# A change to a kernel

A Trainium2 kernel in raw Bass. Each change is traced through the code before it is run; then its result is given, and at the end why.

## The inputs

From the reference program:

~~~python
kernel_name = 'mk_seq_preln_d1_jaxref_r8_2e1bd5'
_drawn_inputs = setup_inputs
def setup_inputs(seed: int=0):
    np.random.seed(seed)
    _w = jnp.asarray
    def _L0_attn_setup():
        import math
        import jax, jax.numpy as jnp
        import numpy as np
        H = 16
        EPS = 1e-06
        def _rmsnorm(x, w):
            xf = x.astype(jnp.float32)
            y = xf * jax.lax.rsqrt(jnp.mean(xf * xf, axis=-1, keepdims=True) + EPS)
            return (y * w).astype(x.dtype)
        key = jax.random.key(seed)
        ks = jax.random.split(key, 4)
        B, S, D = (4, 192, 256)
        return {'x': jax.random.normal(ks[0], (B, S, D), jnp.float32), 'w_qkv': jax.random.normal(ks[1], (D, 3 * D), jnp.float32) * (1.0 / math.sqrt(D)), 'b_qkv': jnp.zeros((3 * D,), jnp.float32), 'q_ln_w': jnp.ones((D,), jnp.float32), 'k_ln_w': jnp.ones((D,), jnp.float32), 'w_out': jax.random.normal(ks[2], (D, D), jnp.float32) * (1.0 / math.sqrt(D)), 'b_out': jnp.zeros((D,), jnp.float32)}
    _L0_attn_in = _L0_attn_setup()
    def _L0_ffn_setup():
        import jax, jax.numpy as jnp
        import numpy as np
        HIDDEN = 256
        INTER = 688
        LUT_SIZE = 16
        def _ghost_linear(x, idx, lut):
            w = lut[idx]
            return jnp.einsum('bsh,oh->bso', x, w)
        key = jax.random.key(seed)
        k_x, k_lut, k_g, k_u, k_d = jax.random.split(key, 5)
        x = jax.random.normal(k_x, (2, 512, HIDDEN), dtype=jnp.float32)
        lut = jax.random.normal(k_lut, (LUT_SIZE,), dtype=jnp.float32) * 0.02
        gate_idx = jax.random.randint(k_g, (INTER, HIDDEN), 0, LUT_SIZE, dtype=jnp.int32)
        up_idx = jax.random.randint(k_u, (INTER, HIDDEN), 0, LUT_SIZE, dtype=jnp.int32)
        down_idx = jax.random.randint(k_d, (HIDDEN, INTER), 0, LUT_SIZE, dtype=jnp.int32)
        return {'x': x, 'lut': lut, 'gate_idx': gate_idx, 'up_idx': up_idx, 'down_idx': down_idx}
    _L0_ffn_in = _L0_ffn_setup()
    _d = {'L0_attn_x': _L0_attn_in['x'], 'L0_attn_w_qkv': _L0_attn_in['w_qkv'], 'L0_attn_b_qkv': _L0_attn_in['b_qkv'], 'L0_attn_q_ln_w': _L0_attn_in['q_ln_w'], 'L0_attn_k_ln_w': _L0_attn_in['k_ln_w'], 'L0_attn_w_out': _L0_attn_in['w_out'], 'L0_attn_b_out': _L0_attn_in['b_out'], 'L0_ffn_lut': _L0_ffn_in['lut'], 'L0_ffn_gate_idx': _L0_ffn_in['gate_idx'], 'L0_ffn_up_idx': _L0_ffn_in['up_idx'], 'L0_ffn_down_idx': _L0_ffn_in['down_idx']}
    _x0 = _d['L0_attn_x']
    _d['L0_attn_x'] = jax.random.normal(jax.random.fold_in(jax.random.key(seed), 1), (4, 1024, 256), dtype=_x0.dtype)
    del _x0
    return _d
def setup_inputs(seed=0):
    import zlib
    import numpy as np
    out = dict(_drawn_inputs(seed))
    spreads = {'L0_attn_b_qkv': (0.0, 0.1),
     'L0_attn_q_ln_w': (1.0, 0.6),
     'L0_attn_k_ln_w': (1.0, 0.587),
     'L0_attn_b_out': (0.0, 0.1)}
    factors = {}
    for name, (base, spread) in spreads.items():
        noise = np.random.default_rng([zlib.crc32(name.encode()), seed]).standard_normal(out[name].shape)
        drawn = base * np.exp(spread * noise) if base else spread * noise
        out[name] = jnp.asarray(drawn.astype(out[name].dtype))
    for name, factor in factors.items():
        out[name] = (out[name] * factor).astype(out[name].dtype)
    return out
~~~

## The kernel

This version passes the check below. Parts that the changes do not touch are left out, as marked.

~~~python
from contextlib import ExitStack
import concourse.bass as bass
from concourse import mybir
F32 = mybir.dt.float32
F32R = mybir.dt.float32r
BF16 = mybir.dt.bfloat16
F16 = mybir.dt.float16
I32 = mybir.dt.int32
ALU = mybir.AluOpType
ACT = mybir.ActivationFunctionType
AX_X = mybir.AxisListType.X
P = 128
BANK = 512
MASKED = -1.0e30
LEAST = -3.0e38
LIFT = 256.0
STEP = 4096.0
class Tally:
    def __init__(self, eng):
        self.eng, self.seen = eng, {}
    def __call__(self, sem, by=1):
        name = sem.name
        self.seen[name] = (sem, self.seen.get(name, (sem, 0))[1] + by)
        return self.seen[name][1]
    def count(self, sem):
        return self.seen.get(sem.name, (sem, 0))[1]
    def settle(self):
        self.eng.drain()
        for sem, n in self.seen.values():
            self.eng.sem_inc(sem, -n)
        self.seen = {}
def layer_kernel(nc, x, w_qkv, b_qkv, q_ln_w, k_ln_w, w_out, b_out, lut, gate_idx, up_idx, down_idx, out):
    B, S, D = x.shape
    H = 16
    HD = D // H
    INTER = gate_idx.shape[0]
    NLUT = lut.shape[0]
    KD = D // P
    RT = S // P
    GH = 4
    NG = H // GH
    QC = 256
    NQC = S // QC
    NTERM = 3
    Q_PART = [0, 1, 0]
    K_PART = [0, 0, 1]
    KROWS = NTERM * HD
    NSHIFT = 2
    SROWS = KROWS + NSHIFT
    HALF = P // 2
    HP = GH // 2
    STACK_DMAS = 2 * 2 * NTERM
    OC = (INTER + P - 1) // P
    FULL = (OC - 1) * P
    LAST = INTER - FULL
    HALF_P = P // 2
# ... lines 57 to 59 left out
    WEND = DOWN0 + OC * D
    NCH = 9
    LUTB = NCH // (B - 1)
    LW = 4 * ((WEND + 4 * NCH - 1) // (4 * NCH))
    WCOLS = NCH * LW
    WROOM = NCH * BANK
    assert S == 4 * D and NCH % (B - 1) == 0 and RT == 8 and KD == 2 and D == 256
    def gate_at(k, oc):
        return GATE0 + (k * OC + oc) * P
    def up_at(k, oc):
        return UP0 + k * FULL + oc * P
    CH = 512
    NCHUNK = B * S // CH
    STATS_AT = {OC - 4: (0,), OC - 3: (1,), OC - 2: (2, 3)}
    TC = CH // P
    UNITS = [(qc, kt) for qc in range(NQC) for kt in range(2 * qc + 2)]
    NU = len(UNITS)
    CHUNK_END = {UNITS.index((qc, 2 * qc + 1)): qc for qc in range(NQC)}
    def is_diag(l):
        qc, kt = UNITS[l]
        return kt >= 2 * qc
    def width(l):
        qc, kt = UNITS[l]
        return P if kt == 2 * qc + 1 else QC
    FILLS = [
        [(4, 0, 512, 0, False)],
        [(5, 0, 512, 0, False)],
        [(6, 0, 512, 0, False)],
        [(7, 0, 512, 0, False)],
        [(0, 0, 128, 0, True), (2, 0, 384, 128, True)],
        [(3, 0, 512, 0, True)],
# ... lines 91 to 94 left out
    NF = len(FILLS) * HP
    FILL_LEAD = 6
    def fill_unit(group, f):
        return NU * (group - 1) - FILL_LEAD + f * NU // NF
    def fills_of(u, nxt):
        groups = range(1, NG + 2 if nxt else NG)
        return [(g, f) for g in groups for f in range(NF) if fill_unit(g, f) == u]
    EARLY = [f for f in range(NF) if fill_unit(1, f) < 0]
    CUT_UNIT = NU - FILL_LEAD - 1
    STEPS = []
# ... lines 105 to 109 left out
    STATS_UNITS = [2, 3, 4, 5]
    EARLY_V = 2
    LUT_UNITS = [l for l in range(NU) if not is_diag((l + 1) % NU)]
    assert len(LUT_UNITS) * NG == NLUT * LUTB
    TAIL = [("C", NG - 1, NQC - 1), ("OT", 3), ("OP", 6), ("OP", 7)]
    def place_jobs(carry, nxt):
# ... lines 116 to 126 left out
        if nxt:
            free = [u for u in range(STATS_UNITS[-1] + 2, 3 * NU - FILL_LEAD - 7) if not jobs[u]]
            for u, step in zip(free, STEPS, strict=False):
                jobs[u] += step
            assert len(free) >= len(STEPS)
# ... lines 132 to 146 left out
    NO_BANK = ("R", "S", "FN", "W")
    NRING = 3
    def turns(uses):
        return {use: i % NRING for i, use in enumerate(uses)}
    def pair_uses(g, f):
        return [("fill", g, f, par) for par in range(2)]
    def unit_uses(u, carry, nxt):
        fills = [pair_uses(g, f) for g, f in fills_of(u, nxt)]
        jobs = [job for job in place_jobs(carry, nxt)[u] if job[0] not in NO_BANK]
        return sum(fills[:1], []) + jobs + sum(fills[1:], [])
    START_TURNS = turns(sum([pair_uses(0, f) for f in range(NF)], []) + [("N", 0)] + [("V", t) for t in range(EARLY_V)]
                        + sum([pair_uses(1, f) for f in EARLY], []))
    BODY_TURNS = {(carry, nxt): turns([use for u in range(NG * NU) for use in unit_uses(u, carry, nxt)] + TAIL)
                  for carry, nxt in ((False, True), (True, True), (True, False))}
    with ExitStack() as ctx:
        def sb(name, shape, dt=F32):
            return ctx.enter_context(nc.sbuf_tensor(name, shape, dt))
        def sem(name):
            return ctx.enter_context(nc.semaphore(name))
# ... lines 166 to 174 left out
        lut_sb = sb("lut_sb", [P, NLUT])
        xin = sb("xin", [P, RT, D])
        xn = sb("xn", [P, 2, D])
        xnT = sb("xnT", [P, KD, S])
# ... lines 179 to 208 left out
        with ExitStack() as attention:
            def sba(name, shape, dt=F32):
                return attention.enter_context(nc.sbuf_tensor(name, shape, dt))
# ... lines 212 to 217 left out
            qs.append(sba(f"qs{NG - 1}", [P, HP, S], F16))
            ks_all = sba("ks", [P, NG, HP, S], F16)
            ks = [ks_all[:, g, :, :] for g in range(NG)]
        whi = sb("whi", [P, WROOM], F32R)
        wlo = sb("wlo", [P, WROOM], F32R)
        hhi = sb("hhi", [P, OC, CH], F32R)
        hlo = sb("hlo", [P, OC - 1, CH], F32R)
        parts_dram = nc.dram_tensor("parts_scratch", (2, 4, P, S), F16, kind="Internal").ap()
        x2_dram = nc.dram_tensor("x2_scratch", (B * S, D), F32, kind="Internal").ap()
        sc = ctx.enter_context(nc.psum_tensor("sc", [P, 2, GH, QC], F32))
        mx = ctx.enter_context(nc.psum_tensor("mx", [P, 2, BANK], F32))
        ov = ctx.enter_context(nc.psum_tensor("ov", [P, BANK], F32))
        ms = ctx.enter_context(nc.psum_tensor("ms", [P, BANK], F32))
        scf = sc[:].rearrange("p a h q -> p (a h q)")
        PROLOGUE = [ms[:, :]] + [scf[:, BANK * i:BANK * (i + 1)] for i in range(3)]
        RING = [ms[:, :], mx[:, 0, :], mx[:, 1, :]]
        class Banks:
            def __init__(self):
                self.turn, self.turns = 0, None
            def of(self, *use):
                if self.turns is None:
                    k = self.turn % len(PROLOGUE)
                    self.turn += 1
                    return k, PROLOGUE[k]
                k = self.turns[use]
                return k, RING[k]
        bias_in, consts_in, x_in = sem("bias_in"), sem("consts_in"), sem("x_in")
        weights_in, wout_in = sem("weights_in"), sem("wout_in")
        bias_cut_ready, bias_placed, made = sem("bias_cut_ready"), sem("bias_placed"), sem("made")
        vaug_made = sem("vaug_made")
        idx_in, idx_read, idx_padded = sem("idx_in"), sem("idx_read"), sem("idx_padded")
        idx_cast, idx_bank, idx_bank_free = sem("idx_cast"), sem("idx_bank"), sem("idx_bank_free")
        xin_used = sem("xin_used")
        xn_ready, xn_free = sem("xn_ready"), sem("xn_free")
        bank_free = [sem(f"bank_free{i}") for i in range(4)]
        misc_act, misc_dve = sem("misc_act"), sem("misc_dve")
        var_ready, rstd_ready = sem("var_ready"), sem("rstd_ready")
        ss_ready, rs_ready, qkn_ready = sem("ss_ready"), sem("rs_ready"), sem("qkn_ready")
        p1_ready, steps_made, scale_ready = sem("p1_ready"), sem("steps_made"), sem("scale_ready")
        parts_ready, parts_stored = sem("parts_ready"), sem("parts_stored")
        stack_ready = [sem(f"stack_ready{g}") for g in range(NG)]
        stack_free = sem("stack_free")
        fill_ready = sem("fill_ready")
        mcut_ready, mcutT_ready = sem("mcut_ready"), sem("mcutT_ready")
        shift_ready = sem("shift_ready")
        sc_ready = sem("sc_ready")
        exp_done, exp_diag, masked = sem("exp_done"), sem("exp_diag"), sem("masked")
        av_done, oT_ready = sem("av_done"), sem("oT_ready")
        xres_in = [sem("xres_in0"), sem("xres_in1")]
        x2_ready = sem("x2_ready")
        x2_stored = [sem("x2_stored0"), sem("x2_stored1")]
        picked_ready, picked_free, lut_done = sem("picked_ready"), sem("picked_free"), sem("lut_done")
        dve_self, pool_self = sem("dve_self"), sem("pool_self")
# ... lines 271 to 277 left out
        f_stored = [sem("f_stored0"), sem("f_stored1")]
        x_rows = x.rearrange("b (t p) d -> b p t d", p=P)
        x_flat = x.rearrange("b s d -> (b s) d")
        out_flat = out.rearrange("b s d -> (b s) d")
        x2f = xin[:, :, :].rearrange("p (c t) d -> p c t d", c=2)
        silu = probs[:, :, :, :].rearrange("p a h q -> p a (h q)")[:, :, 0:CH]
        hf = xnT[:, :, 0:CH]
        yt = x2t
        xnf = [xnT[:, t // 2, S // 2 + t % 2 * D:S // 2 + (t % 2 + 1) * D] for t in range(TC)]
        idx_i = wlook[:, :].bitcast(I32)
        idx_gu = idx_i[:, 0:2 * OC * D].rearrange("p (g c d) -> p g c d", g=2, c=OC)
        idx_down = idx_i[:, 2 * OC * D:2 * OC * D + KD * INTER].rearrange("p (h n) -> p h n", h=KD)
        idx_gub = probs[:, :, :, :].rearrange("p a h q -> p (a h q)").bitcast(BF16)[:, 0:2 * OC * D].rearrange("p (g c d) -> p g c d", g=2, c=OC)
        idx_downb = attn[:, :, :].rearrange("p t d -> p (t d)").bitcast(BF16)[:, 0:KD * INTER].rearrange("p (h n) -> p h n", h=KD)
        IDX_BANKS = []
        for i in range(2):
            for k in range(KD):
                to = [(gate_at(k, 0), 0, INTER)] if i == 0 else [(up_at(k, 0), 0, FULL), (gate_at(k, OC - 1) + HALF_P, FULL, LAST)]
                IDX_BANKS.append(((0,), P, to, [idx_gub[0:min(P, INTER - c * P), i, c, k * P:(k + 1) * P] for c in range(OC)]))
        for c0, c1 in ((0, 4), (4, OC - 1), (OC - 1, OC)):
            rows = min(P, INTER - c0 * P)
            IDX_BANKS.append(((0,) if rows == P else (0, HALF_P), rows, [(DOWN0 + c0 * D, 0, (c1 - c0) * D)],
                              [idx_downb[:, h, c * P:c * P + rows] for c in range(c0, c1) for h in range(KD)]))
        bias_row = attn[0:3, 0:4, :].rearrange("p a d -> p (a d)")
        bias_rest = attn[0:3, 4:8, :].rearrange("p a d -> p (a d)")
        bias_cut = parts[0:3, :, :, :].rearrange("p i a s -> p (i a s)").bitcast(BF16)[:, 0:3 * 4 * D].rearrange("p (i c) -> p i c", i=3)
        GB = [scf[:, 0:BANK], scf[:, BANK:2 * BANK]]
        UB = [scf[:, 2 * BANK:3 * BANK], scf[:, 3 * BANK:4 * BANK]]
        YB = [mx[:, 0, :], mx[:, 1, :]]
        TB = [ov[:, :], ms[:, :]]
        block = ctx.enter_context(nc.Block())
        @block.sync
        def _(sp):
            n = Tally(sp)
            sp.dma_start(xin[:, :, :], x_rows[0]).then_inc(x_in, 16)
            sp.dma_start(bias_row[:, 0:3 * D], b_qkv.partition_broadcast(3)).then_inc(bias_in, 16)
            sp.dma_start(bias_row[:, 3 * D:], b_out.partition_broadcast(3)).then_inc(bias_in, 16)
            sp.dma_start(wqkv[:, :, :], w_qkv.rearrange("(k p) n -> p k n", p=P)).then_inc(weights_in, 16)
            sp.dma_start(lnw[:, 0:D], q_ln_w.partition_broadcast(P)).then_inc(consts_in, 16)
            sp.dma_start(lnw[:, D:], k_ln_w.partition_broadcast(P)).then_inc(consts_in, 16)
            sp.wait_ge(bias_cut_ready, 1)
            for i in range(3):
                sp.dma_start(bias[i:i + 1, :], bias_cut[i:i + 1, i, :]).then_inc(bias_placed, 16)
            sp.dma_start(wout[:, :, :], w_out.rearrange("(k p) n -> p k n", p=P)).then_inc(wout_in, 16)
            sp.dma_start(lut_sb[:, :], lut.partition_broadcast(P)).then_inc(consts_in, 16)
            def parts_out(quarters):
                for i in quarters:
                    sp.wait_ge(parts_ready, n(parts_ready))
                    cols = slice(i * S // 4, (i + 1) * S // 4)
                    sp.dma_start(parts_dram[:, :, :, cols].rearrange("i a p s -> p i a s"),
                                 parts[:, :, :, cols]).then_inc(parts_stored, 16)
                if 3 in quarters:
                    sp.wait_ge(parts_stored, n(parts_stored, 4 * 16))
            def stack(g):
                p0 = (g % 2) * (GH * HD)
                for dst, half, terms in ((qs[g], g // 2, Q_PART), (ks[g], 2 + g // 2, K_PART)):
                    for j, part in enumerate(terms):
                        heads = parts_dram[part, half, p0:p0 + GH * HD, :].rearrange("(h e d) s -> e d h s", e=2, d=HD)
                        for par in range(2):
                            r = HALF * par + HD * j
                            sp.dma_start(dst[r:r + HD, :, :], heads[par]).then_inc(stack_ready[g], 16)
            def shift(g):
                sp.wait_ge(mcutT_ready, n(mcutT_ready))
                for i in range(NSHIFT):
                    for par in range(2):
                        r, c = HALF * par + KROWS + i, GH * RT * i + HP * RT * par
                        sp.dma_start(qs[g][r:r + 1, :, :].rearrange("p h (t n) -> p (h t) n", n=P),
                                     mcutT[c:c + HP * RT, :]).then_inc(shift_ready, 16)
            def x2_out(r0, t):
                sp.wait_ge(x2_ready, n(x2_ready))
                sp.dma_start(x2_dram[bass.ds(r0 + t * P, P), :], x2t[:, t % 2, :]).then_inc(x2_stored[t % 2], 16)
            sp.sem_inc(stack_free, 1)
            parts_out(range(4))
            sp.wait_ge(steps_made, 1)
            for g in range(NG - 1):
                stack(g)
            shift(0)
            def body(b, carry, nxt):
                if nxt:
                    sp.wait_ge(xin_used, n(xin_used))
                    sp.dma_start(xin[:, :, :], x_rows[b + 1]).then_inc(x_in, 16)
                else:
                    sp.wait_ge(xin_used, n(xin_used))
# ... lines 361 to 395 left out
            n.settle()
            body(0, False, True)
            with sp.Fori(1, B - 1) as b:
                body(b, True, True)
            body(B - 1, True, False)
            def ffn_pair(i, more):
                for c in range(2):
                    r0 = (2 * i + c) * CH
                    for t in range(TC):
                        sp.wait_ge(f_out_ready, n(f_out_ready))
                        sp.dma_start(out_flat[bass.ds(r0 + t * P, P), :], yt[:, t % 2, :]).then_inc(f_stored[t % 2], 16)
                    if more:
                        sp.wait_ge(f_x2_used, n(f_x2_used))
                        sp.dma_start(x2f[:, c], x2_dram[bass.ds(r0 + 2 * CH, CH), :].rearrange("(t p) d -> p t d", p=P)
                                     ).then_inc(f_x2_in[c], 16)
                n.settle()
            with sp.Fori(0, NCHUNK // 2 - 1) as i:
                ffn_pair(i, True)
            ffn_pair(NCHUNK // 2 - 1, False)
        @block.gpsimd
        def _(pool):
            n = Tally(pool)
            nc.gpsimd.memset(ident[:, :], 0.0).then_inc(pool_self, 1)
            pool.wait_ge(pool_self, 1)
            nc.gpsimd.affine_select(out=ident[:, :], in_=ident[:, :], compare_op=ALU.not_equal, fill=1.0, base=0,
                                    pattern=[[-1, P]], channel_multiplier=1).then_inc(pool_self, 1)
            pool.wait_ge(pool_self, 2)
            nc.gpsimd.tensor_copy(identb[:, :], ident[:, :])
            nc.gpsimd.tensor_copy(identh[:, :], ident[:, :])
            nc.gpsimd.memset(causal[:, :], 0.0).then_inc(pool_self, 1)
            pool.wait_ge(pool_self, 3)
            tri = causal[:, BANK - P:]
            nc.gpsimd.affine_select(out=tri, in_=tri, compare_op=ALU.is_ge, fill=MASKED, base=0,
                                    pattern=[[-1, P]], channel_multiplier=1)
            nc.gpsimd.memset(minus_half[:, :], -0.5)
            pool.drain().then_inc(made, 1)
            def roots_of_rows(m):
                pool.wait_ge(var_ready, n(var_ready))
                nc.gpsimd.tensor_tensor(rstd[:, 0:m], var[:, 0:m], minus_half[:, 0:m], ALU.pow).then_inc(rstd_ready, 1)
            def roots_of_qk(t):
                pool.wait_ge(ss_ready, n(ss_ready))
                nc.gpsimd.tensor_scalar(sse[:, t % 2, :], ss[:, t % 2, :], D * 1e-6, None, ALU.add).then_inc(pool_self, 1)
                pool.wait_ge(pool_self, n(pool_self))
                nc.gpsimd.tensor_tensor(rs[:, t % 2, :], sse[:, t % 2, :], minus_half[:, 0:2],
                                        ALU.pow).then_inc(rs_ready, 1)
            pool.sem_inc(pool_self, -3)
            nc.gpsimd.memset(vaug[:, :, :, :].rearrange("p t h c -> p (t h c)"), 0.0).then_inc(pool_self, 1)
            pool.wait_ge(pool_self, n(pool_self))
            nc.gpsimd.memset(vaug[:, :, :, HD:HD + 1], 1.0).then_inc(vaug_made, 1)
            roots_of_rows(RT)
            nc.gpsimd.memset(ks_all[:, :, :, :].rearrange("p g h s -> p (g h s)"), STEP).then_inc(steps_made, 1)
            for step in STEPS:
                for kind, t in step:
                    if kind == "K":
                        roots_of_qk(t)
            pool.wait_ge(idx_read, 1)
            nc.gpsimd.memset(wlook[:, :], 0.0)
            n.settle()
            def body(b, carry, nxt):
                jobs = place_jobs(carry, nxt)
                step = 0
                for u in range(NG * NU):
                    l = u % NU
                    if is_diag(l):
                        pool.wait_ge(exp_diag, n(exp_diag))
                        p = probs[:, u % 2, :, 0:P]
                        nc.gpsimd.affine_select(out=p, in_=p, compare_op=ALU.is_ge, fill=0.0, base=0,
                                                pattern=[[0, GH], [1, P]], channel_multiplier=-1).then_inc(masked, 1)
                    for job in jobs.get(u - 1, []):
                        if job[0] == "K":
                            roots_of_qk(job[1])
                    if nxt and u == STATS_UNITS[-1] + 1:
                        roots_of_rows(RT)
                    if ("S", 0) in jobs.get(u - 1, []):
                        roots_of_rows(TC)
                    if nxt and l in LUT_UNITS:
                        i = step % LUTB
                        pool.wait_ge(picked_ready, n(picked_ready))
                        w = wlook[:, bass.ds((b * LUTB + i) * LW, LW)]
                        nc.gpsimd.tensor_tensor(w, w, picked[:, step % 2, 0:LW], ALU.add).then_inc(picked_free, 1)
                        step += 1
                n.settle()
            body(0, False, True)
            with pool.Fori(1, B - 1) as b:
                body(b, True, True)
            pool.drain().then_inc(lut_done, 1)
            body(B - 1, True, False)
            with pool.Fori(0, NCHUNK // 2 - 1) as i:
                roots_of_rows(TC)
# ... lines 485 to 488 left out
        def _(act):
            n = Tally(act)
            def x_part(t):
                act.wait_ge(misc_act, n(misc_act))
                k, m = banks.of("X", t)
                nc.scalar.copy(xnT[:, :, t * P:(t + 1) * P],
                               m[:, 0:D].rearrange("p (k r) -> p k r", k=KD)).then_inc(bank_free[k], 1)
            def v_part(t):
                act.wait_ge(misc_act, n(misc_act))
                k, m = banks.of("V", t)
                nc.scalar.copy(vaug[:, t, :, 0:HD],
                               m[:, 0:D].rearrange("p (h c) -> p h c", h=H)).then_inc(bank_free[k], 1)
            def qk_part(i, t):
                act.wait_ge(misc_act, n(misc_act))
                k, m = banks.of("QK"[i], t)
                nc.scalar.copy(qkraw[:, t % 2, i * D:(i + 1) * D], m[:, 0:D])
                last = nc.scalar.activation(sqj[:, i, :], m[:, 0:D], ACT.Square, accum_out=ss[:, t % 2, i:i + 1])
                if i == 0:
                    last.then_inc(bank_free[k], 1)
                else:
                    last.then_inc(ss_ready, 1)
                    act.drain().then_inc(bank_free[k], 1)
            def t_part(t):
                act.wait_ge(misc_act, n(misc_act))
                k, m = banks.of("T", t)
                nc.scalar.copy(parts[:, 0, :, t * P:(t + 1) * P],
                               m.rearrange("p (a r) -> p a r", a=4)).then_inc(p1_ready, 1)
            banks = Banks()
            full = (OC - 1) * P
            for i, src in enumerate((gate_idx, up_idx)):
                act.dma_start(idx_gu[:, i, 0:OC - 1, :], src[0:full, :].rearrange("(c p) d -> p c d", p=P)).then_inc(idx_in, 16)
                act.dma_start(idx_gu[0:LAST, i, OC - 1, :], src[full:, :]).then_inc(idx_in, 16)
            act.dma_start(idx_down[:, :, :], down_idx.rearrange("(h p) n -> p h n", p=P)).then_inc(idx_in, 16)
            act.wait_ge(made, 1)
            for step in STEPS:
                for kind, t in step:
                    if kind == "X":
                        x_part(t)
                    elif kind in "QK":
                        qk_part("QK".index(kind), t)
                    elif kind == "T":
                        t_part(t)
            act.wait_ge(idx_in, 5 * 16)
            act.wait_ge(idx_padded, 1)
            for i in range(2):
                nc.scalar.copy(idx_gub[:, i, 0:OC - 1, :], idx_gu[:, i, 0:OC - 1, :])
                nc.scalar.copy(idx_gub[0:LAST, i, OC - 1, :], idx_gu[0:LAST, i, OC - 1, :])
            nc.scalar.copy(idx_downb[:, :, :], idx_down[:, :, :]).then_inc(idx_cast, 1)
            for seq, (parts0, rows, to, _) in enumerate(IDX_BANKS):
                act.wait_ge(idx_bank, seq + 1)
                for p0 in parts0:
                    for c0, at, cols in to:
                        last = nc.scalar.copy(idxT[p0:p0 + rows, c0:c0 + cols],
                                              PROLOGUE[seq % 4].bitcast(BF16)[p0:p0 + rows, at:at + cols])
                last.then_inc(idx_bank_free, 1)
            act.wait_ge(vaug_made, 1)
            banks.turns = START_TURNS
            for t in range(EARLY_V):
                v_part(t)
            act.wait_ge(scale_ready, 1)
            n.settle()
            def x_high(c, p, bank):
                nc.scalar.copy(xTh[:, c, :, 2 * p * P:2 * (p + 1) * P].rearrange("p k (t r) -> p t k r", t=2),
                               bank.rearrange("p (t k r) -> p t k r", t=2, k=KD)).then_inc(f_xhi_ready, 1)
            def body(b, carry, nxt):
                jobs = place_jobs(carry, nxt)
                banks.turns = BODY_TURNS[carry, nxt]
                def out_chunk(u):
                    act.wait_ge(av_done, u + 1)
                    c = u // NU * NQC + CHUNK_END[u % NU]
                    nc.scalar.copy(oT[:, c % 2, :], ov[:, 0:QC]).then_inc(oT_ready, 1)
                def job_part(job):
                    kind = job[0]
                    if kind == "V":
                        v_part(job[1])
                    elif kind == "X":
                        x_part(job[1])
                    elif kind in "QK":
                        qk_part("QK".index(kind), job[1])
                    elif kind == "T":
                        t_part(job[1])
                    elif kind == "FT":
                        act.wait_ge(misc_act, n(misc_act))
                        x_high(0, job[1], banks.of(*job)[1])
                    elif kind == "W":
                        cols = slice(job[1] * LW, (job[1] + 1) * LW)
                        nc.scalar.copy(whi[:, cols], wlook[:, cols]).then_inc(f_w_hi, 1)
                    elif kind == "OT":
                        act.wait_ge(misc_act, n(misc_act))
                        k, m = banks.of(*job)
                        nc.scalar.copy(attnT[:, :, :, :].rearrange("p t k r -> p (t k r)"), m).then_inc(bank_free[k], 1)
                for u in range(NG * NU):
                    l = u % NU
                    if u >= 2:
                        if (l - 2) % NU in CHUNK_END:
                            out_chunk(u - 2)
                        act.wait_ge(av_done, u - 1)
                    n(av_done)
                    act.wait_ge(sc_ready, n(sc_ready))
                    w = width(l)
                    s = sc[:, u % 2, :, 0:w]
# ... lines 590 to 598 left out
                n.settle()
            body(0, False, True)
            with act.Fori(1, B - 1) as b:
                body(b, True, True)
            act.wait_ge(lut_done, 1)
            body(B - 1, True, False)
            def ffn_pair(more):
                for c in range(2):
                    for oc in range(OC):
                        act.wait_ge(f_gu_ready, n(f_gu_ready))
                        if oc < OC - 1:
                            nc.scalar.activation(silu[:, oc % 2, :], GB[oc % 2], ACT.Silu).then_inc(f_silu_ready, 1)
# ... lines 611 to 613 left out
                    for p in range(TC // 2) if more or c == 0 else []:
                        act.wait_ge(f_tr_ready, n(f_tr_ready))
                        x_high(1 - c, p, TB[p])
                n.settle()
            with act.Fori(0, NCHUNK // 2 - 1) as i:
                ffn_pair(True)
            ffn_pair(False)
        @block.vector
        def _(dve):
            n = Tally(dve)
            def own():
                nc.vector.engine_nop().then_inc(dve_self, 1)
                dve.wait_ge(dve_self, n(dve_self))
            def signal(s):
                nc.vector.engine_nop().then_inc(s, 1)
            banks = Banks()
            nc.vector.memset(ones3[:, :], 1.0)
            nc.vector.memset(mfull[:, :], LEAST)
            for k in range(KD):
                nc.vector.memset(idxT[:, gate_at(k, OC - 1):gate_at(k, OC - 1) + P], -1.0)
            nc.vector.memset(idxT[:, DOWN0 + (OC - 1) * D:], -1.0).then_inc(idx_padded, 1)
            def rows_var(m):
                own()
                for t in range(m):
                    nc.vector.bn_aggr(mv[:, t, :], stats[:, t, :])
                own()
                nc.vector.tensor_scalar(var[:, 0:m], mv[:, 0:m, 1], 1e-5, None, ALU.add).then_inc(var_ready, 1)
            def normed(to, row, t):
                return nc.vector.tensor_scalar(to, row, mv[:, t, 0:1], rstd[:, t:t + 1], ALU.subtract, ALU.mult)
            def batch_stats(i):
                if i == 0:
                    dve.wait_ge(x_in, n(x_in, 16))
                for t in (2 * i, 2 * i + 1):
                    nc.vector.bn_stats(stats[:, t, :], xin[:, t, :])
                if i == RT // 2 - 1:
                    rows_var(RT)
            def norm_tile(t):
                if t == 0:
                    dve.wait_ge(rstd_ready, n(rstd_ready))
                dve.wait_ge(xn_free, n(xn_free))
                normed(xn[:, t % 2, :], xin[:, t, :], t).then_inc(xn_ready, 1)
                if t == RT - 1:
                    signal(xin_used)
            def qk_norm(t):
                dve.wait_ge(rs_ready, n(rs_ready))
                nc.vector.tensor_scalar(qkn[:, 0:D], qkraw[:, t % 2, 0:D], rs[:, t % 2, 0:1], float(D ** 0.5) * LIFT,
                                        ALU.mult, ALU.mult)
                nc.vector.scalar_tensor_tensor(
                    out=qkn[:, D:], in0=qkraw[:, t % 2, D:], scalar=rs[:, t % 2, 1:2], in1=lnw[:, 0:D],
                    op0=ALU.mult, op1=ALU.mult).then_inc(qkn_ready, 1)
            def t_part(t):
                dve.wait_ge(p1_ready, n(p1_ready))
                k, m = banks.of("T", t)
                cols = slice(t * P, (t + 1) * P)
                nc.vector.tensor_tensor(parts[:, 1, :, cols], m.rearrange("p (a r) -> p a r", a=4),
                                        parts[:, 0, :, cols], ALU.subtract).then_inc(bank_free[k], 1)
                if t % 2 == 1:
                    signal(parts_ready)
# ... lines 672 to 675 left out
                for qt, k0, w, col, diag in pieces:
                    src = m[:, col:col + w]
                    c = (par * HP + hh) * RT + qt
                    at = slice(c, c + 1)
                    if diag:
                        last = nc.vector.tensor_tensor_reduce(
                            out=maxj[:, k, col:col + w], in0=src, in1=causal[:, BANK - w:], scale=1.0, scalar=LEAST,
                            op0=ALU.add, op1=ALU.max, accum_out=mdiag[:, at])
                    else:
                        last = nc.vector.reduce_max(mfull[:, at], src, AX_X)
                last.then_inc(bank_free[k], 1)
            def cut_maxima():
                own()
                nc.vector.tensor_tensor(mrow[:, :], mdiag[:, :], mfull[:, :], ALU.max)
                own()
                nc.vector.tensor_scalar(mcut[:, 0, :], mrow[:, :], -1.0 / STEP, None, ALU.mult)
                own()
                nc.vector.scalar_tensor_tensor(out=mcut[:, 1, :], in0=mrow[:, :], scalar=-1.0 / STEP, in1=mcut[:, 0, :],
                                               op0=ALU.mult, op1=ALU.subtract).then_inc(mcut_ready, 1)
            def n_part(group):
                dve.wait_ge(misc_dve, n(misc_dve))
                k, m = banks.of("N", group)
                nc.vector.tensor_copy(mcutT[0:HALF, :], m[0:HALF, 0:P // 2].bitcast(F16)).then_inc(bank_free[k], 1)
                signal(mcutT_ready)
            dve.sem_inc(xn_free, 2)
            for i in range(RT // 2):
                batch_stats(i)
            dve.wait_ge(bias_in, 16 * 2)
            nc.vector.tensor_copy(bias_cut[:, 0, :], bias_row[:, :])
            own()
            nc.vector.tensor_tensor(bias_rest[:, :], bias_row[:, :], bias_cut[:, 0, :], ALU.subtract)
            own()
            nc.vector.tensor_copy(bias_cut[:, 1, :], bias_rest[:, :])
            own()
            nc.vector.tensor_tensor(bias_cut[:, 2, :], bias_rest[:, :], bias_cut[:, 1, :],
                                    ALU.subtract).then_inc(bias_cut_ready, 1)
            norm_tile(0)
            norm_tile(1)
            dve.wait_ge(consts_in, 16 * 3)
            nc.vector.tensor_tensor(lnw[:, 0:D], lnw[:, 0:D], lnw[:, D:], ALU.mult)
            own()
            nc.vector.tensor_reduce(wmax[:, :], lnw[:, 0:D], AX_X, ALU.max, apply_absolute_value=True)
            own()
            nc.vector.tensor_scalar(wmax[:, :], wmax[:, :], 2.0 ** -100, 2.0 ** 126, ALU.max, ALU.min)
            own()
            nc.vector.tensor_scalar(wpow[:, :].bitcast(I32), wmax[:, :].bitcast(I32), 0x7F800000, None, ALU.bitwise_and)
            own()
            nc.vector.reciprocal(winv[:, :], wpow[:, :])
            nc.vector.tensor_scalar(escale[:, :], wpow[:, :], 1.0 / (LIFT * LIFT * float(HD ** 0.5)), None,
                                    ALU.mult).then_inc(scale_ready, 1)
            own()
            nc.vector.tensor_scalar(lnw[:, 0:D], lnw[:, 0:D], winv[:, 0:1], float(D ** 0.5) * LIFT, ALU.mult, ALU.mult)
            own()
            for step in STEPS:
                for kind, t in step:
                    if kind == "X" and 0 < t < RT - 1:
                        norm_tile(t + 1)
                    if kind == "R":
                        qk_norm(t)
                    elif kind == "T":
                        t_part(t)
                    else:
# ... lines 738 to 752 left out
            def chunk_stats(c, tiles):
                if 0 in tiles:
                    dve.wait_ge(f_x2_in[c], n(f_x2_in[c], 16))
                for t in tiles:
                    nc.vector.bn_stats(stats[:, t, :], x2f[:, c, t, :])
            def norm_rows(c):
                dve.wait_ge(rstd_ready, n(rstd_ready))
                for t in range(TC):
                    normed(xnf[t], x2f[:, c, t, :], t).then_inc(f_xn_ready, 1)
            def x_low(c, p, bank):
                dve.wait_ge(f_xhi_ready, n(f_xhi_ready))
                cols = slice(2 * p * P, 2 * (p + 1) * P)
                return nc.vector.tensor_tensor(xTl[:, c, :, cols].rearrange("p k (t r) -> p t k r", t=2),
                                               bank.rearrange("p (t k r) -> p t k r", t=2, k=KD),
                                               xTh[:, c, :, cols].rearrange("p k (t r) -> p t k r", t=2).bitcast(F32),
                                               ALU.subtract)
            def body(b, carry, nxt):
# ... lines 770 to 772 left out
                def job_part(job):
                    kind = job[0]
                    if kind == "T":
                        t_part(job[1])
                    elif kind == "R":
                        qk_norm(job[1])
                    elif kind == "S":
                        chunk_stats(0, range(TC))
                        rows_var(TC)
                    elif kind == "FN":
                        norm_rows(0)
                    elif kind == "FT":
                        k, m = banks.of(*job)
                        x_low(0, job[1], m).then_inc(bank_free[k], 1)
                    elif kind == "W":
                        dve.wait_ge(f_w_hi, n(f_w_hi))
                        cols = slice(job[1] * LW, (job[1] + 1) * LW)
                        nc.vector.tensor_tensor(wlo[:, cols], wlook[:, cols], whi[:, cols].bitcast(F32), ALU.subtract)
                    elif kind == "N":
                        n_part(job[1])
                    elif kind == "C":
                        g, qc = job[1:3]
                        dve.wait_ge(misc_dve, n(misc_dve))
# ... lines 796 to 799 left out
                        nc.vector.tensor_tensor(
                            attn[:, 2 * qc:2 * qc + 2, g * GH * HD:(g + 1) * GH * HD].rearrange("p t (h c) -> p t h c", h=GH),
                            o[:, :, :, 0:HD], rden[:, qc % 2, :, :].unsqueeze(3).broadcast_to([P, 2, GH, HD]),
                            ALU.mult).then_inc(bank_free[k], 1)
                    elif kind == "OP":
                        t = job[1]
                        dve.wait_ge(x2_stored[t % 2], n(x2_stored[t % 2], 16))
# ... lines 807 to 812 left out
                for u in range(NG * NU):
# ... lines 814 to 821 left out
                    if nxt and u in STATS_UNITS:
                        batch_stats(STATS_UNITS.index(u))
                    soon = STATS_UNITS[-1] + 1
                    for job in [job for v in range(NG * NU) if max(v - 2, soon) == u for job in jobs[v]]:
# ... lines 826 to 836 left out
                n.settle()
            body(0, False, True)
            with dve.Fori(1, B - 1) as b:
                body(b, True, True)
            body(B - 1, True, False)
            for i in range(2):
                dve.wait_ge(x2_stored[i], n(x2_stored[i], 16))
# ... lines 844 to 879 left out
            with dve.Fori(0, NCHUNK // 2 - 1) as i:
                ffn_pair(True)
            ffn_pair(False)
            for i in range(2):
                dve.wait_ge(f_stored[i], n(f_stored[i], 16))
        @block.tensor
        def _(pe):
            n = Tally(pe)
            banks, reads = Banks(), {}
            def take(*use):
                k, m = banks.of(*use)
                pe.wait_ge(bank_free[k], n(bank_free[k]))
                reads[use] = k, n.count(bank_free[k]) + 1
                return m
            def evacuated(*use):
                k, count = reads[use]
                pe.wait_ge(bank_free[k], count)
            def transpose_rows(t):
                m = take("X", t)
                pe.wait_ge(xn_ready, n(xn_ready))
                for h in range(KD):
                    last = nc.tensor.transpose(m[:, h * P:(h + 1) * P], xn[:, t % 2, h * P:(h + 1) * P], ident[:, :])
                last.then_inc(misc_act, 1)
            def project(kind, t):
                m = take(kind, t)
                c0 = "QKV".index(kind) * D
                nc.tensor.matmul(m[:, 0:D], ones3[:, :], bias[:, c0:c0 + D], start=True, stop=False)
                for h in range(KD):
                    last = nc.tensor.matmul(m[:, 0:D], xnT[:, h, t * P:(t + 1) * P], wqkv[:, h, c0:c0 + D],
                                            start=False, stop=h == KD - 1)
                    if kind == "Q" and h == 0:
                        last.then_inc(xn_free, 1)
                last.then_inc(misc_act, 1)
            def queries(t):
                evacuated("X", t)
                project("Q", t)
            def transpose_qk(t):
                m = take("T", t)
                pe.wait_ge(qkn_ready, n(qkn_ready))
                for a in range(4):
                    last = nc.tensor.transpose(m[:, a * P:(a + 1) * P], qkn[:, a * P:(a + 1) * P], ident[:, :])
                last.then_inc(misc_act, 1)
            def fill(group, f):
                ms = [take("fill", group, f, par) for par in range(2)]
                g = group % NG
                hh, pieces = f // len(FILLS), FILLS[f % len(FILLS)]
                for i, (qt, k0, w, col, _) in enumerate(pieces):
                    for par in range(2):
                        rows = slice(HALF * par, HALF * par + KROWS)
                        last = nc.tensor.matmul(ms[par][:, col:col + w], qs[g][rows, hh, qt * P:(qt + 1) * P],
                                                ks[g][rows, hh, k0:k0 + w], start=True, stop=True)
                        if i == len(pieces) - 1:
                            last.then_inc(fill_ready, 1)
            def transpose_maxima(group):
                m = take("N", group)
                pe.wait_ge(mcut_ready, n(mcut_ready))
                nc.tensor.transpose(m[0:HALF, 0:P // 2].bitcast(F16), mcut[:, :, :].rearrange("p a c -> p (a c)"),
                                    identh[:, :]).then_inc(misc_dve, 1)
            def scores(g, l, u):
                qc, kt = UNITS[l]
                w = width(l)
                q0 = (qc + 1) * QC - w
                if l == 0:
                    pe.wait_ge(shift_ready, n(shift_ready, 2 * NSHIFT * 16))
                for hh in range(HP):
                    for par in range(2):
                        rows = slice(HALF * par, HALF * par + SROWS)
                        last = nc.tensor.matmul(sc[:, u % 2, par * HP + hh, 0:w], ks[g][rows, hh, kt * P:(kt + 1) * P],
                                                qs[g][rows, hh, q0:q0 + w], start=True, stop=True)
                last.then_inc(sc_ready, 1)
# ... lines 950 to 952 left out
            for step in STEPS:
                for kind, t in step:
                    if kind == "X":
                        transpose_rows(t)
                    elif kind == "Q":
                        if t == 0:
                            pe.wait_ge(weights_in, 16)
                            pe.wait_ge(bias_placed, 48)
                        queries(t)
                    elif kind == "K":
                        project("K", t)
                    elif kind == "T":
                        transpose_qk(t)
            for job in (("Q", RT - 1), ("K", RT - 1), ("T", RT - 2), ("T", RT - 1)):
# ... lines 967 to 997 left out
            def transpose_pair(p, bank, done):
                for i in range(2):
                    pe.wait_ge(f_xn_ready, n(f_xn_ready))
                    for k in range(KD):
                        last = nc.tensor.transpose(bank[:, (i * KD + k) * P:(i * KD + k + 1) * P],
                                                   xnf[2 * p + i][:, k * P:(k + 1) * P], ident[:, :])
                last.then_inc(done, 1)
            def body(b, carry, nxt):
# ... lines 1006 to 1008 left out
                def job_part(job):
                    kind = job[0]
                    if kind == "V":
                        project("V", job[1])
                    elif kind == "X":
                        transpose_rows(job[1])
                    elif kind == "Q":
                        queries(job[1])
                    elif kind == "K":
                        project("K", job[1])
                    elif kind == "T":
                        if job[1] == 0:
                            pe.wait_ge(stack_ready[NG - 1], n(stack_ready[NG - 1], STACK_DMAS * 16))
                        transpose_qk(job[1])
                    elif kind == "N":
                        transpose_maxima(job[1])
                    elif kind == "FT":
                        transpose_pair(job[1], take(*job), misc_act)
                    elif kind == "C":
                        g, qc = job[1:3]
                        m = take(*job)
# ... lines 1030 to 1034 left out
                        last.then_inc(misc_dve, 1)
                    elif kind == "OT":
                        evacuated("C", NG - 1, *job[1:])
                        m = take(*job)
# ... lines 1039 to 1042 left out
                        last.then_inc(misc_act, 1)
                    elif kind == "OP":
                        evacuated("OT", job[1] // 2, *job[2:])
                        m = take(*job)
                        nc.tensor.matmul(m[:, 0:D], ones3[:, :], bias[:, 3 * D:], start=True, stop=False)
                        for k in range(KD):
                            last = nc.tensor.matmul(m[:, 0:D], attnT[:, job[1] % 2, k, :], wout[:, k, :],
                                                    start=False, stop=k == KD - 1)
                        last.then_inc(misc_dve, 1)
                for u in range(total):
                    g, l = divmod(u, NU)
                    fills = fills_of(u, nxt)
                    def some_fills(k):
                        for _ in range(min(k, len(fills))):
                            group, f = fills.pop(0)
                            if f == 0 and group != NG - 1 or (group, f) == (NG - 1, 0) and not nxt:
                                pe.wait_ge(stack_ready[group % NG], n(stack_ready[group % NG], STACK_DMAS * 16))
                            fill(group, f)
# ... lines 1061 to 1064 left out
                    if u + 2 < total:
                        scores((u + 2) // NU, (u + 2) % NU, u + 2)
                    elif nxt:
                        scores(0, (u + 2) % NU, u + 2)
                    for job in jobs[u]:
# ... lines 1070 to 1091 left out
                n.settle()
            body(0, False, True)
            with pe.Fori(1, B - 1) as b:
                body(b, True, True)
            body(B - 1, True, False)
            for k in range(NRING):
                pe.wait_ge(bank_free[k], 1)
# ... lines 1099 to 1101 left out
            def weight(at, width, high):
                return (whi if high else wlo)[:, at:at + width]
# ... lines 1104 to 1136 left out
            with pe.Fori(0, NCHUNK // 2 - 1) as i:
                ffn_pair(True)
            ffn_pair(False)
_INS = ['L0_attn_x', 'L0_attn_w_qkv', 'L0_attn_b_qkv', 'L0_attn_q_ln_w', 'L0_attn_k_ln_w', 'L0_attn_w_out',
        'L0_attn_b_out', 'L0_ffn_lut', 'L0_ffn_gate_idx', 'L0_ffn_up_idx', 'L0_ffn_down_idx']
def kernel(**inputs):
    import numpy as _np
    import concourse.bacc as _bacc
    from concourse import mybir as _mybir
    from concourse.bass_utils import run_bass_kernel_spmd as _run
    nc = _bacc.Bacc("TRN2", target_bir_lowering=False, num_devices=1)
    arrays, args = {}, []
    for name in _INS:
        a = _np.ascontiguousarray(inputs[name])
        arrays[f"in_{name}_dram"] = a
        args.append(nc.dram_tensor(f"in_{name}_dram", a.shape, _mybir.dt.from_np(a.dtype), kind="ExternalInput").ap())
    shape = inputs['L0_attn_x'].shape
    args.append(nc.dram_tensor("out_0_dram", shape, _mybir.dt.float32, kind="ExternalOutput").ap())
# ... lines 1155 to 1158 left out
~~~

## The check

Each version is built for the chip and then run in the instruction-level simulator with its race detector on. The run must end, and the outputs must be finite and agree with the reference within bounds. A version can fail by a data race, a semaphore race, a deadlock, NaN or inf, wrong values, a read of memory that it has not written, or a refusal by the build. The simulator fills memory that was never written with NaN and refuses most reads of bytes that still belong to an earlier tile. The race detector takes semaphore waits and drains, with what follows from them, as order. Queue order serves between TensorE's matmuls and transposes, except in the row-tile case below; on another engine it does not order a compute instruction's write after an earlier compute instruction's read, whatever the distance. It also counts as data races, when nothing orders them, two engines on one PSUM bank and 32-partition quadrant, reads included; two matmuls from different row tiles of one tiling mode into one bank and quadrant; and two Pool instructions in which different Q7 cores both read or both write the same 16 partitions, the cores being counted from each operand's start partition. A wait on an engine's compute instruction covers its earlier compute instructions. Most reads of SBUF or PSUM bytes last written under another tensor's name are refused, padding included.

## Change 1, to the kernel above

~~~diff
--- before.py
+++ after.py
@@ -1,3 +1,4 @@
+import struct
 from contextlib import ExitStack
 import concourse.bass as bass
 from concourse import mybir
@@ -15,6 +16,7 @@
 LEAST = -3.0e38
 LIFT = 256.0
 STEP = 4096.0
+STEP_PAIR = struct.unpack("<f", struct.pack("<ee", STEP, STEP))[0]
 class Tally:
     def __init__(self, eng):
         self.eng, self.seen = eng, {}
@@ -241,6 +243,7 @@
                     return k, PROLOGUE[k]
                 k = self.turns[use]
                 return k, RING[k]
+        x_first = [sem(f"x_first{i}") for i in range(RT // 2)]
         bias_in, consts_in, x_in = sem("bias_in"), sem("consts_in"), sem("x_in")
         weights_in, wout_in = sem("weights_in"), sem("wout_in")
         bias_cut_ready, bias_placed, made = sem("bias_cut_ready"), sem("bias_placed"), sem("made")
@@ -309,7 +312,8 @@
         @block.sync
         def _(sp):
             n = Tally(sp)
-            sp.dma_start(xin[:, :, :], x_rows[0]).then_inc(x_in, 16)
+            for i in range(RT // 2):
+                sp.dma_start(xin[:, 2 * i:2 * i + 2, :], x_rows[0][:, 2 * i:2 * i + 2, :]).then_inc(x_first[i], 16)
             sp.dma_start(bias_row[:, 0:3 * D], b_qkv.partition_broadcast(3)).then_inc(bias_in, 16)
             sp.dma_start(bias_row[:, 3 * D:], b_out.partition_broadcast(3)).then_inc(bias_in, 16)
             sp.dma_start(wqkv[:, :, :], w_qkv.rearrange("(k p) n -> p k n", p=P)).then_inc(weights_in, 16)
@@ -442,8 +446,8 @@
             nc.gpsimd.memset(vaug[:, :, :, :].rearrange("p t h c -> p (t h c)"), 0.0).then_inc(pool_self, 1)
             pool.wait_ge(pool_self, n(pool_self))
             nc.gpsimd.memset(vaug[:, :, :, HD:HD + 1], 1.0).then_inc(vaug_made, 1)
+            nc.gpsimd.memset(ks_all[:, :, :, :].rearrange("p g h s -> p (g h s)").bitcast(F32), STEP_PAIR).then_inc(steps_made, 1)
             roots_of_rows(RT)
-            nc.gpsimd.memset(ks_all[:, :, :, :].rearrange("p g h s -> p (g h s)"), STEP).then_inc(steps_made, 1)
             for step in STEPS:
                 for kind, t in step:
                     if kind == "K":
@@ -515,6 +519,8 @@
                                m.rearrange("p (a r) -> p a r", a=4)).then_inc(p1_ready, 1)
             banks = Banks()
             full = (OC - 1) * P
+            act.wait_ge(x_first[RT // 2 - 1], 16)
+            act.wait_ge(weights_in, 16)
             for i, src in enumerate((gate_idx, up_idx)):
                 act.dma_start(idx_gu[:, i, 0:OC - 1, :], src[0:full, :].rearrange("(c p) d -> p c d", p=P)).then_inc(idx_in, 16)
                 act.dma_start(idx_gu[0:LAST, i, OC - 1, :], src[full:, :]).then_inc(idx_in, 16)
@@ -640,8 +646,10 @@
                 nc.vector.tensor_scalar(var[:, 0:m], mv[:, 0:m, 1], 1e-5, None, ALU.add).then_inc(var_ready, 1)
             def normed(to, row, t):
                 return nc.vector.tensor_scalar(to, row, mv[:, t, 0:1], rstd[:, t:t + 1], ALU.subtract, ALU.mult)
-            def batch_stats(i):
-                if i == 0:
+            def batch_stats(i, first=False):
+                if first:
+                    dve.wait_ge(x_first[i], 16)
+                elif i == 0:
                     dve.wait_ge(x_in, n(x_in, 16))
                 for t in (2 * i, 2 * i + 1):
                     nc.vector.bn_stats(stats[:, t, :], xin[:, t, :])
@@ -699,7 +707,7 @@
                 signal(mcutT_ready)
             dve.sem_inc(xn_free, 2)
             for i in range(RT // 2):
-                batch_stats(i)
+                batch_stats(i, True)
             dve.wait_ge(bias_in, 16 * 2)
             nc.vector.tensor_copy(bias_cut[:, 0, :], bias_row[:, :])
             own()
~~~

### Trace

1. The diff, hunk by hunk.
- Import of `struct`; new constant `STEP_PAIR`, two fp16 copies of `STEP` read as one fp32.
- Four new semaphores `x_first[0..3]` (RT = 8).
- SP: the one load of `xin` on `x_in` becomes four loads of two row tiles, each on its own `x_first[i]`.
- Pool: the memset of `ks_all` moves ahead of `roots_of_rows(RT)` and is issued as fp32 through a bitcast; it still increments `steps_made`.
- ACT: two waits, on `x_first[3]` and `weights_in`, before its index DMAs.
- DVE: `batch_stats` takes `first`; the prologue waits on `x_first[i]` for each i instead of once on `x_in`.

2. The constant. fp16 4096 = 2^12 has exponent field 12 + 15 = 27 and zero mantissa, so its bits are 0x6C00. `struct.pack("<ee", STEP, STEP)` gives bytes 00 6C 00 6C; as `<f` that is 0x6C006C00. The exponent field is 0xD8 = 216, so the number is normal, about 2^89. Is anything lost on the way through a Python float? A double holds every fp32 exactly, and conversion back gives the same bits. It is neither a NaN nor a subnormal, so an fp32 path preserves it. Each half of the word is 4096.0 in fp16, and byte order does not matter because the halves are equal.

3. The shape of the fp32 view. `ks_all` is [P, NG, HP, S] = [128, 4, 2, 1024] fp16, so 8192 elements or 16384 bytes per partition. `rearrange("p g h s -> p (g h s)")` is one contiguous run starting at offset 0, and the bitcast makes 4096 fp32 words, covering every byte that the old memset covered. Is the operand legal? GpSimd writes SBUF here, and fp32 needs a start at a multiple of 4; the tensor is viewed from its own start, and the Trainium skill's SBUF page asks for element alignment. The tensor's base address is not printed; SBUF tensors ahead of it are mostly multiples of 4 bytes per partition (`qs` is HP·S·2 = 4096 bytes). Bitcasts after a rearrange already appear (`probs[...].bitcast(BF16)`), and a width-changing one too (`m[0:HALF, 0:P // 2].bitcast(F16)`). The direction from 2 to 4 bytes has no printed precedent, but 8192 is even and the run is dense. This leaves a small risk in the builder only. The bytes remain under the name `ks`.

4. The moved memset. Who else touches those bytes earlier? `ks_all` is allocated inside `attention`; `whi`, `wlo`, `hhi`, `hlo` are allocated after that stack closes and may overlay it. Their printed writers are the "W" jobs, after the prologue; the FFN's lines that write them are left out. The index work in the prologue goes to `wlook`, `probs`, `attn` and `idxT`, different tensors. Formerly the memset came after the `var_ready` wait inside `roots_of_rows`; did that wait protect `ks_all` from anything? Before `var_ready` DVE writes `ones3`, `mfull`, `idxT`, `stats`, `mv`, `var`: none is `ks_all`. So nothing was ordered by it for this buffer.

5. After the memset: SP runs `parts_out(range(4))`, then `sp.wait_ge(steps_made, 1)`, then `stack(g)` writes rows HALF·par + HD·j, j = 0..2, i.e. 0..47 and 64..111 of `ks[g]`. Rows 48, 49 and 112, 113 keep 4096.0 for the scores, whose rows are HALF·par to HALF·par + 50. The last stack, g = 3, is issued by the same SP program after the wait. PE reaches `ks` through `stack_ready` and `shift_ready`, both SP DMA increments that follow the wait. The write of `ks_all` is thus before each printed read. On Pool, neighbours are the `vaug` memset and the pow on `var`/`rstd`; they share no bytes with it. Its increment sits on the memset itself, so completion is what is signalled.

6. Could the earlier memset create a cycle? It waits for nothing new: it follows two `vaug` memsets and `pool_self`. `roots_of_rows(RT)` simply comes later on the queue, and DVE's first `norm_tile` waits for `rstd_ready`; Pool gets there without any dependence on DVE other than `var_ready`. No cycle.

7. SP's four loads. `x_rows[0]` is [p, t, d]; slices 2i:2i+2 for i = 0, 1, 2, 3 are tiles 0-1, 2-3, 4-5, 6-7, covering all 8. Source and destination shapes are both [128, 2, 256]. The slowest dimension is 128 partitions. Each DMA has its own semaphore, so the Trainium skill's DMA page warning about two in-flight DMAs filling one count does not bite. None of the four waits, nor do the bias loads or the `wqkv` load behind them.

8. DVE. Prologue i = 0: wait `x_first[0]` ≥ 16, then `bn_stats` of tiles 0 and 1. i = 1: `x_first[1]`, tiles 2 and 3. i = 3: `x_first[3]`, tiles 6 and 7, then `rows_var(8)`. Every tile read has its own DMA waited for first. `norm_tile(t)` reads `xin` later on the same engine, after all four waits. Could the wrong branch be taken in the loop? In the body `batch_stats(STATS_UNITS.index(u))` leaves `first=False`, so i = 0 takes the `elif` and waits on `x_in`; i = 1..3 rely on that wait, one DMA covering the whole of `xin`.

9. Counts of `x_in`. Before, SP gave +16 in the prologue and DVE tallied 16. Now neither happens. Does body 0 agree? SP issues the load of `x_rows[b + 1]` with +16 after `xin_used`; DVE waits `n(x_in, 16)` with a tally missing `x_in`, so 16, and `settle` takes back 16. The prologue tail of DVE is partly left out, so the settle there is not visible; yet with or without it the tally starts at 0 and the semaphore at 0. Body 1 (in `Fori(1, 3)`) again sees 0 → 16 → 0, body 2 the same, and body 3 with `nxt` false neither loads nor waits. Consistent.

10. Overwrite of `xin` in body 0: the DMA waits for `xin_used`, signalled by DVE after `norm_tile(7)`, after DVE's waits on all four `x_first`. The write-after-write on `xin` against the four first loads is thereby ordered, and the reads as well. `x_first` is never decremented and never incremented again, so each wait has a single increment to meet, even with ACT and DVE both waiting on `x_first[3]`.

11. ACT. `act.wait_ge(x_first[RT // 2 - 1], 16)` and `act.wait_ge(weights_in, 16)` come before anything ACT does. Could SP be waiting for ACT first? SP's first wait is `bias_cut_ready`, issued after the x loads, bias loads, `wqkv` and `lnw` loads; so the two increments depend on no engine. ACT then issues five index DMAs, and `act.wait_ge(idx_in, 5 * 16)` still counts 80. `weights_in` is raised once by 16 and only waited on by PE and ACT outside a tally, so no clear races with it. The delay changes only time.

12. Semaphore supply: the printed list is some 70 names plus the lines left out, against the 256 on the core, of which some are reserved; four more fit. The new names are defined before the engine blocks that use them, and no new SBUF or PSUM is taken.

13. Weighing. The riskiest new access is the fp32-viewed, earlier memset of `ks_all`; it is closed by `sp.wait_ge(steps_made, 1)` ahead of every `stack`, and its bit pattern is 4096.0 twice. The split load is closed by `dve.wait_ge(x_first[i], 16)` for each pair. The residual doubt is the builder's handling of the widening bitcast. The forecast is that this version passes.

Verdict before the run: it passes the check (chance of passing: 93 in 100).

### Result

The version passed the check. It also gave the right result on a Trainium2 chip.

## Why change 1 passed

A near version failed with a semaphore race:

~~~text
SemaphoreRace: DVE (I-2478) waits for semaphore $102 x_in >= 16, which can be met by SP (I-52) (incremented it to 16) and also by SP (I-55) (incremented it to 64): on hardware the wait may pass after either.
~~~

From that version to this one:

~~~diff
--- before.py
+++ after.py
@@ -244,4 +244,5 @@
                 k = self.turns[use]
                 return k, RING[k]
+        x_first = [sem(f"x_first{i}") for i in range(RT // 2)]
         bias_in, consts_in, x_in = sem("bias_in"), sem("consts_in"), sem("x_in")
         weights_in, wout_in = sem("weights_in"), sem("wout_in")
@@ -313,5 +314,5 @@
             n = Tally(sp)
             for i in range(RT // 2):
-                sp.dma_start(xin[:, 2 * i:2 * i + 2, :], x_rows[0][:, 2 * i:2 * i + 2, :]).then_inc(x_in, 16)
+                sp.dma_start(xin[:, 2 * i:2 * i + 2, :], x_rows[0][:, 2 * i:2 * i + 2, :]).then_inc(x_first[i], 16)
             sp.dma_start(bias_row[:, 0:3 * D], b_qkv.partition_broadcast(3)).then_inc(bias_in, 16)
             sp.dma_start(bias_row[:, 3 * D:], b_out.partition_broadcast(3)).then_inc(bias_in, 16)
@@ -519,5 +520,5 @@
             banks = Banks()
             full = (OC - 1) * P
-            act.wait_ge(x_in, RT // 2 * 16)
+            act.wait_ge(x_first[RT // 2 - 1], 16)
             act.wait_ge(weights_in, 16)
             for i, src in enumerate((gate_idx, up_idx)):
@@ -646,6 +647,8 @@
             def normed(to, row, t):
                 return nc.vector.tensor_scalar(to, row, mv[:, t, 0:1], rstd[:, t:t + 1], ALU.subtract, ALU.mult)
-            def batch_stats(i, arrivals=1):
-                if i < arrivals:
+            def batch_stats(i, first=False):
+                if first:
+                    dve.wait_ge(x_first[i], 16)
+                elif i == 0:
                     dve.wait_ge(x_in, n(x_in, 16))
                 for t in (2 * i, 2 * i + 1):
@@ -705,5 +708,5 @@
             dve.sem_inc(xn_free, 2)
             for i in range(RT // 2):
-                batch_stats(i, RT // 2)
+                batch_stats(i, True)
             dve.wait_ge(bias_in, 16 * 2)
             nc.vector.tensor_copy(bias_cut[:, 0, :], bias_row[:, :])
~~~

The change splits one load of `xin` into four DMAs that are in flight together. The place that could most easily break is the count DVE waits on before each pair of tiles. Here each load increments its own semaphore, `x_first[i]`, and `dve.wait_ge(x_first[i], 16)` can be met by one DMA only.

The near version sent all four loads to `x_in` and waited for rising counts. Its message names the first such wait, `x_in >= 16`: one SP load (I-52) brought the semaphore to 16, another (I-55) to 64. Most likely the pair is the first and fourth load. The four DMAs may complete in any order, so a count of 16 does not say that tiles 0 and 1 have landed. The DMA page of the Trainium skill gives the same rule: one semaphore per in-flight slot, since engine completions of a later DMA can fill an earlier one's count.

In the kernel before the change, a single DMA incremented `x_in` by 16, so the wait had one source. In the loop that still holds: `elif i == 0` waits on `x_in` for one whole load of `x_rows[b + 1]`. ACT's new wait, `act.wait_ge(x_first[RT // 2 - 1], 16)`, also has a single source.

The trace in hindsight. The forecast was right. Step 7 decided it: each DMA has its own semaphore, so the hazard of two in-flight DMAs filling one count does not arise; step 10 adds that each wait has a single increment to meet. Step 12's "some 70 names" is a miscount, since the printed list makes 61 semaphores, and its conclusion that four more fit stands. The pass settles, for the build, the doubt left in steps 3 and 13 about the widening bitcast of `ks_all` to fp32, and the chip result agrees. Step 9 noted that part of DVE's prologue tail is left out and argued the `x_in` tally both ways without it.

To carry over. When one load is split into several DMAs in flight together, check that a wait for an early piece counts a semaphore that no later piece can increment, unless that increment is ordered after the wait or after the increments that the wait counts.
